# Layer norm, causal rotary attention and 2:4-sparse gated FFN, eight cores

A Trainium2 kernel in raw Bass for eight cores, and a series of changes to it. Each change is traced through the code, then its result is given.

Each of eight cores takes half the query blocks of one batch element, normalizes all its tokens, and runs rotary causal attention, the output projection, a gated FFN whose hidden values are thinned to the two largest squares of four, and out = Silu(down) * projection + x. Five engine programs (sync, tensor, scalar, vector, gpsimd) are written by hand over one SBUF arena and eight PSUM banks, and named semaphores alone order them. GpSimd streams and casts 256 weight pieces of 128 by 2048 through ringA (six slots) and then ringB (nine slots), and waits in `wait_piece_free` before it reloads a slot. Attention runs in 129 windows in which scores, softmax, transposes, the value product and the next group's projections are interleaved. The down projection accumulates 64 weight pieces against 64 hT tiles into eight banks, which ScalarE, VectorE and the sync queue drain through the four g4 buffers.

## The inputs

The reference program's inputs, by name, type and shape, before any split over the cores:

~~~text
L0_attn_x: float32 [4, 2048, 2048]
L0_attn_w_atten: float32 [6144, 2048]
L0_attn_w_proj: float32 [2048, 2048]
L0_ffn_w_gate: float32 [2048, 8192]
L0_ffn_w_up: float32 [2048, 8192]
L0_ffn_w_down: float32 [8192, 2048]
~~~

## The kernel

This version passes the check below.

~~~python
import numpy as np
import ml_dtypes
from contextlib import ExitStack
import concourse.bass as bass
import concourse.mybir as mybir
from concourse.bass_utils import run_bass_kernel_spmd
F32 = mybir.dt.float32
BF16 = mybir.dt.bfloat16
ALU = mybir.AluOpType
AF = mybir.ActivationFunctionType
B, T, C, H, D, I = 4, 2048, 2048, 16, 128, 8192
NF = C // 128
OWN = T // 2
NB = OWN // 128
NW = H * NB
NG = H // 2
NLN = T // 128
NGB = I // 512
NGU = 8 * NGB
NA = 6 * NG
NPIECE = NA + 16 + NGU + 64
NRA, NRB = 6, 9
SCALE = float(1.0 / np.sqrt(128.0))
LN_EPS = 1e-5
class Arena:
    def __init__(self, ap, cols):
        self.ap = ap
        self.cols = cols
        self.ptr = 0
        self.marks = []
    def alloc(self, f32cols, dtype=F32):
        f32cols = int(f32cols)
        a = self.ptr
        assert a + f32cols <= self.cols, f"arena overflow {a}+{f32cols}>{self.cols}"
        self.ptr = a + f32cols
        v = self.ap[:, a:a + f32cols]
        if dtype == BF16:
            v = v.bitcast(BF16)
        return v
    def mark(self):
        self.marks.append(self.ptr)
    def release(self):
        self.ptr = self.marks.pop()
SEMS = [
    "dID", "dMK", "dRC", "dRS", "v_const",
    "dX0", "dX1", "dX2", "dX3", "v_bs", "v_ba", "a_ln", "a_rs", "v_nx", "p_xt", "a_xe",
    *[f"dA{i}" for i in range(6)], *[f"dB{i}" for i in range(9)],
    "p_u", "a_u", "dSW0", "dSW1", "v_t1", "v_t2", "v_ro",
    "p_s", "v_mx", "v_nm", "a_ex", "v_rc", "v_nr", "p_t", "p_t1", "v_te", "a_te", "p_pv", "a_y",
    "p_pj", "a_se", "dS0", "dS1", "dS2", "dS3",
    "p_gt", "p_up", "a_si", "v_h", "a_hq", "a_hb", "v_ch",
    "dSP0", "dSP1", "dHR0", "dHR1", "dHR2", "dHR3",
    "p_dp", "p_dg", "a_g", "dSI0", "dSI1", "dSI2", "dXI0", "dXI1", "dXI2",
    "v_c1", "v_c2", "dOUT0", "dOUT1", "dOUT2", "dOUT3",
]
def unit_table():
    units = []
    for tt in range(4):
        units += [(0, "k", 0, tt)] + [(0, "q", 0, tt)] * (tt < 2)
        units += [(0, "k", 1, tt)] + [(0, "q", 1, tt)] * (tt < 2)
        units += [(0, "v", 0, 2 * tt), (0, "v", 0, 2 * tt + 1)]
    for g in range(1, NG):
        units += [(g, "k", 0, tt) for tt in range(4)] + [(g, "q", 0, tt) for tt in range(2)]
        units += [(g, "v", 0, i) for i in range(8)]
        units += [(g, "k", 1, tt) for tt in range(4)] + [(g, "q", 1, tt) for tt in range(2)]
    return units
UNITS = unit_table()
ROPE_NO = {}
for _u, (_g, _kind, _h, _t) in enumerate(UNITS):
    if _kind != "v":
        ROPE_NO[_u] = len(ROPE_NO)
ROPE_UNIT = {r: u for u, r in ROPE_NO.items()}
PIECE_OF = {("k", 0): 0, ("q", 0): 1, ("k", 1): 4, ("q", 1): 5}
def last_unit_of_piece(n):
    g, role = n // 6, n % 6
    best = 0
    for u, (ug, kind, h2, _) in enumerate(UNITS):
        if ug == g and (role in (2, 3) if kind == "v" else PIECE_OF[kind, h2] == role):
            best = u
    return best
LAST_UNIT = [last_unit_of_piece(n) for n in range(NA)]
STEPS = [17, 18, 19, 20, 20, 21, 22, 23]
def second_batches(w):
    return 4 * ((w + 1) // NB) + max(0, (w + 1) % NB - 4)
def cut(first, last):
    out = []
    while first < last:
        u = first // 16
        to = min(last, 16 * u + 16)
        out.append((20 + u, first - 16 * u, to - 16 * u))
        first = to
    return out
def window_table():
    rows = []
    pos = 0
    for w in range(NW + 1):
        pv = (w - 3) // 2 if w % 2 == 1 and w >= 3 else None
        if w // 16 < NG - 1:
            n = STEPS[w % NB]
            a = 0 if pv is not None else 3
            parts = (cut(pos, pos + a), cut(pos + a, pos + n))
            pos += n
        else:
            parts = ([], [])
        rows.append((pv, parts))
    return rows
WINDOWS = window_table()
DOWN = [(fc, q) for fc in range(4) for q in (0, 1)] + [(fc, q) for fc in range(4) for q in (2, 3)]
DOWN += [(fc, q) for fc in range(4, NF) for q in range(4)]
def ended(part):
    return [u for u, _, to in part if to == 16]
def ln_tables():
    units = [0] * 4
    for tt in range(3):
        n = 6 if tt < 2 else 4
        units += [6 * min(tt, 2) + (n * (i + 1)) // 4 for i in range(4)]
    ropes = [0] + [sum(1 for u in ROPE_NO if u < units[i - 1]) for i in range(1, NLN)]
    return units, ropes
LN_UNITS, LN_ROPES = ln_tables()
LEAVE_EARLY = [ended(WINDOWS[w][1][0]) for w in range(NW + 1)]
LEAVE_LATE = [ended(WINDOWS[w][1][1]) for w in range(NW + 1)]
def build_nc():
    nc = bass.Bass("TRN2", target_bir_lowering=False)
    xN = nc.dram_tensor("xN", [T, C], F32, kind="ExternalInput").ap()
    xT = nc.dram_tensor("xT", [C, OWN], F32, kind="ExternalInput").ap()
    wqkv = nc.dram_tensor("wqkv", [NA, 128, 2048], F32, kind="ExternalInput").ap()
    wp = nc.dram_tensor("wp", [16, 128, 2048], F32, kind="ExternalInput").ap()
    wgu = nc.dram_tensor("wgu", [NGU, 128, 2048], F32, kind="ExternalInput").ap()
    wd = nc.dram_tensor("wd", [64, 128, 2048], F32, kind="ExternalInput").ap()
    ropeC = nc.dram_tensor("ropeC", [128, T], F32, kind="ExternalInput").ap()
    ropeS = nc.dram_tensor("ropeS", [128, T], F32, kind="ExternalInput").ap()
    ident = nc.dram_tensor("ident", [128, 128], BF16, kind="ExternalInput").ap()
    mask = nc.dram_tensor("mask", [128, 256], BF16, kind="ExternalInput").ap()
    out = nc.dram_tensor("out", [C, OWN], F32, kind="ExternalOutput").ap()
    d_s = nc.dram_tensor("d_s", [C, OWN], F32).ap()
    d_hT = nc.dram_tensor("d_hT", [128, 32 * OWN], BF16).ap()
    st = ExitStack()
    ARENA_COLS = 49088
    arena_t = st.enter_context(nc.sbuf_tensor("arena", [128, ARENA_COLS], F32))
    A = Arena(arena_t.ap(), ARENA_COLS)
    KB = 256
    eps_c = A.alloc(1)
    bst = [A.alloc(24) for _ in range(2)]
    bmv = [A.alloc(2) for _ in range(2)]
    rs = [A.alloc(1) for _ in range(2)]
    mx = [A.alloc(1) for _ in range(2)]
    nm = [A.alloc(1) for _ in range(2)]
    den = [A.alloc(1) for _ in range(2)]
    rc = [A.alloc(1) for _ in range(2)]
    assert A.ptr <= KB
    A.ptr = KB
    xn_h = [A.alloc(32 * KB, BF16) for _ in range(2)]
    xnv = [v[:].rearrange("p (c x) -> p c x", x=OWN) for v in xn_h]
    RING = A.ptr
    ringA = [A.alloc(4 * KB, BF16) for _ in range(NRA)]
    YALL = A.ptr
    y_all = A.alloc(32 * KB, BF16)
    yav = y_all[:].rearrange("p (c x) -> p c x", x=OWN)
    ATT = A.ptr
    kh = [A.alloc(4 * KB, BF16) for _ in range(3)]
    khv = [v[:].rearrange("p (j o x) -> p j o x", o=2, x=128) for v in kh]
    qh = [A.alloc(2 * KB, BF16) for _ in range(3)]
    vg = [A.alloc(8 * KB, BF16) for _ in range(2)]
    vgv = [v[:].rearrange("p (j o d) -> p j o d", o=2, d=256) for v in vg]
    PEXP = A.ptr
    pexp = A.alloc(8 * KB)
    pbf = A.alloc(4 * KB, BF16)
    pT = A.alloc(8 * KB, BF16)
    pTv = pT[:].rearrange("p (k x) -> p k x", x=256)
    ROPE = A.ptr
    rcos = A.alloc(4 * KB, BF16)
    rsin = A.alloc(4 * KB, BF16)
    raw = [A.alloc(KB, BF16) for _ in range(2)]
    xsw = [A.alloc(KB, BF16) for _ in range(2)]
    t1 = A.alloc(2 * KB)
    t2 = A.alloc(2 * KB)
    mk_sb = A.alloc(128, BF16)
    id_sb = A.alloc(64, BF16)
    A.ptr = YALL
    x_nat = [A.alloc(8 * KB) for _ in range(4)]
    A.ptr = PEXP
    xb = [A.alloc(4 * KB, BF16) for _ in range(2)]
    A.ptr = ROPE
    ringB = ringA + [A.alloc(4 * KB, BF16) for _ in range(NRB - NRA)]
    A.ptr = KB + 32 * KB
    hT = [A.alloc(2 * KB, BF16) for _ in range(16)]
    A.ptr = YALL
    hT += [A.alloc(2 * KB, BF16) for _ in range(16)]
    hT_res = [A.ap[:, a:a + 32 * KB].bitcast(BF16).rearrange("p (c x) -> p c x", x=OWN)
              for a in (KB + 32 * KB, YALL)]
    A.ptr = ATT
    q_sb = [A.alloc(8 * KB) for _ in range(2)]
    hbf = [A.alloc(4 * KB, BF16) for _ in range(2)]
    hi = A.alloc(4 * KB)
    lo = A.alloc(4 * KB)
    h_sb = [A.alloc(2 * KB) for _ in range(2)]
    sg = [A.alloc(2 * KB) for _ in range(2)]
    SPILL = A.ptr
    hspill = [A.alloc(4 * KB, BF16) for _ in range(2)]
    A.ptr = SPILL
    s_stage = [A.alloc(2 * KB) for _ in range(4)]
    qv = [v[:].rearrange("p (r x) -> p r x", x=512) for v in q_sb]
    hbv = [v[:].rearrange("p (r x) -> p r x", x=512) for v in hbf]
    hiv = hi[:].rearrange("p (r x) -> p r x", x=512)
    lov = lo[:].rearrange("p (r x) -> p r x", x=512)
    mkv = lo[:].bitcast(BF16).rearrange("p (r x) -> p r x", x=512)
    hspv = [v[:].rearrange("p (r x) -> p r x", x=512) for v in hspill]
    A.ptr = KB
    hT += [A.alloc(2 * KB, BF16) for _ in range(16)]
    A.ptr = ATT
    hT += [A.alloc(2 * KB, BF16) for _ in range(16)]
    hT_mid = A.ap[:, KB:KB + 32 * KB].bitcast(BF16)
    hT_hi = A.ap[:, ATT:ATT + 32 * KB].bitcast(BF16)
    g4 = [A.alloc(2 * KB) for _ in range(4)]
    s_in = [A.alloc(2 * KB) for _ in range(3)]
    x_in = [A.alloc(2 * KB) for _ in range(3)]
    assert A.ptr <= ROPE
    nc.const_aps.register(F32, LN_EPS, eps_c[:, 0:1])
    psum = st.enter_context(nc.psum_tensor("ps", [128, 8 * 512], F32)).ap()
    ps = [psum[:, i * 512:(i + 1) * 512] for i in range(8)]
    psX = [v[:].bitcast(BF16).rearrange("p (c x) -> p c x", x=128) for v in ps]
    S = {name: st.enter_context(nc.semaphore(name)) for name in SEMS}
    def wait_piece(e, n):
        if n < NA:
            e.wait_ge(S[f"dA{n % NRA}"], 16 * (n // NRA + 1))
        else:
            e.wait_ge(S[f"dB{(n - NA) % NRB}"], 16 * ((n - NA) // NRB + 1))
    def wait_piece_free(e, n):
        if n < NA:
            e.wait_ge(S["p_u"], LAST_UNIT[n] + 1)
        elif n < NA + 16:
            e.wait_ge(S["p_pj"], 2 * (n - NA) + 2)
        elif n < NA + 16 + NGU:
            e.wait_ge(S["p_up"], 2 * ((n - NA - 16) // 2) + 2)
        else:
            fc, q = DOWN[n - NA - 16 - NGU]
            if q == 3:
                e.wait_ge(S["p_dg"], 2 * fc + 2)
            else:
                e.wait_ge(S["p_dp"], sum(1 for d in DOWN[:n - NA - 16 - NGU + 1] if d[1] != 3))
    def prog_sync(e):
        e.dma_start(out=id_sb[:], in_=ident[:]).then_inc(S["dID"], 16)
        e.dma_start(out=mk_sb[:], in_=mask[:]).then_inc(S["dMK"], 16)
        def swap(r):
            e.wait_ge(S["a_u"], ROPE_UNIT[r] + 1)
            if r >= 2:
                e.wait_ge(S["v_t2"], r - 1)
            e.dma_start(out=xsw[r % 2][0:64, :], in_=raw[r % 2][64:128, :]).then_inc(S[f"dSW{r % 2}"], 16)
            e.dma_start(out=xsw[r % 2][64:128, :], in_=raw[r % 2][0:64, :]).then_inc(S[f"dSW{r % 2}"], 16)
        r = 0
        for i in range(NLN):
            if i >= 4:
                while r < LN_ROPES[i - 4]:
                    swap(r)
                    r += 1
                e.wait_ge(S["v_nx"], i - 3)
            e.dma_start(out=x_nat[i % 4][:], in_=xN[i * 128:(i + 1) * 128, :]).then_inc(S[f"dX{i % 4}"], 16)
        while r < len(ROPE_NO):
            swap(r)
            r += 1
        for k in range(32):
            fc, half = k // 2, k % 2
            e.wait_ge(S["a_se"], k + 1)
            e.dma_start(out=d_s[fc * 128:(fc + 1) * 128, half * 512:(half + 1) * 512],
                        in_=s_stage[k % 4][:]).then_inc(S[f"dS{k % 4}"], 16)
        d_hTv = d_hT[:].rearrange("p (c x) -> p c x", x=OWN)
        for w in range(16):
            gb, half = 8 + w // 2, w % 2
            e.wait_ge(S["v_ch"], 7 * (2 * gb + half) + 7)
            e.dma_start(out=d_hTv[:, 4 * (gb - 8):4 * (gb - 8) + 4, half * 512:(half + 1) * 512],
                        in_=hspv[w % 2]).then_inc(S[f"dSP{w % 2}"], 16)
        e.wait_ge(S["p_up"], 128)
        for i in range(4):
            e.wait_ge(S["dSP0"], 16 * (2 * i + 2))
            e.wait_ge(S["dSP1"], 16 * (2 * i + 2))
            dst = hT_mid if i < 2 else hT_hi
            e.dma_start(out=dst[:, (i % 2) * 8 * OWN:(i % 2 + 1) * 8 * OWN],
                        in_=d_hT[:, i * 8 * OWN:(i + 1) * 8 * OWN]).then_inc(S[f"dHR{i}"], 16)
        def load_sx(k):
            fc, half, b = k // 2, k % 2, k % 3
            rows = slice(fc * 128, (fc + 1) * 128)
            cols = slice(half * 512, (half + 1) * 512)
            if k >= 3:
                e.wait_ge(S["v_c2"], k - 2)
            e.dma_start(out=s_in[b], in_=d_s[rows, cols]).then_inc(S[f"dSI{b}"], 16)
            e.dma_start(out=x_in[b], in_=xT[rows, cols]).then_inc(S[f"dXI{b}"], 16)
        for j in range(4):
            e.wait_ge(S[f"dS{j}"], 16 * 8)
        load_sx(0)
        load_sx(1)
        load_sx(2)
        for k in range(2 * NF):
            fc, half = k // 2, k % 2
            e.wait_ge(S["v_c2"], k + 1)
            e.dma_start(out=out[fc * 128:(fc + 1) * 128, half * 512:(half + 1) * 512],
                        in_=g4[k % 4][:]).then_inc(S[f"dOUT{k % 4}"], 16)
            if k + 3 < 2 * NF:
                load_sx(k + 3)
    def prog_tensor(e):
        def steps(part):
            for u, s0, s1 in part:
                g, kind, h2, tile = UNITS[u]
                bank = ps[4 + u % 2]
                if s0 == 0 and u >= 2:
                    e.wait_ge(S["a_u"], u - 1)
                if kind == "v":
                    if s0 == 0:
                        wait_piece(e, 6 * g + 2)
                        wait_piece(e, 6 * g + 3)
                    wv = [ringA[(6 * g + 2 + i) % NRA][:].rearrange("p (c d) -> p c d", d=256) for i in range(2)]
                    for mi in range(2 * s0, 2 * s1):
                        tc, f = 2 * tile + mi // NF, mi % NF
                        if g == 0 and f == 0:
                            e.wait_ge(S["a_xe"], 2 * (tc + 1))
                        mm = e.matmul(bank[:, (mi // NF) * 256:(mi // NF + 1) * 256],
                                      xnv[tc // 8][:, f, (tc % 8) * 128:(tc % 8 + 1) * 128],
                                      wv[f // 8][:, f % 8, :], start=(f == 0), stop=(f == NF - 1))
                else:
                    n = 6 * g + PIECE_OF[kind, h2]
                    if s0 == 0:
                        wait_piece(e, n)
                        if g == 0:
                            e.wait_ge(S["a_xe"], 8 * (tile + 1))
                    w = ringA[n % NRA][:].rearrange("p (c d) -> p c d", d=128)
                    for f in range(s0, s1):
                        mm = e.matmul(bank[:], w[:, f, :],
                                      xnv[tile // 2][:, f, (tile % 2) * 512:(tile % 2 + 1) * 512],
                                      start=(f == 0), stop=(f == NF - 1))
                if s1 == 16:
                    mm.then_inc(S["p_u"])
        def turn_x(i):
            e.wait_ge(S["v_nx"], i + 1)
            for b in range(2):
                if i >= 2:
                    e.wait_ge(S["a_xe"], 2 * (i - 2) + b + 1)
                for c in range(8):
                    mm = e.transpose(psX[2 * (i % 2) + b][:, c, :],
                                     xb[i % 2][:, (8 * b + c) * 128:(8 * b + c + 1) * 128], id_sb[:])
                mm.then_inc(S["p_xt"])
        def turn_p(w):
            n = 2 * (w % NB + 1)
            e.wait_ge(S["v_nr"], w + 1)
            if w:
                e.wait_ge(S["v_te"], w)
            for k in range(min(8, n)):
                mm = e.transpose(psX[6][:, k, :], pbf[:, k * 128:(k + 1) * 128], id_sb[:])
            mm.then_inc(S["p_t"])
            if n > 8:
                if second_batches(w - 1):
                    e.wait_ge(S["a_te"], second_batches(w - 1))
                e.wait_ge(S["a_y"], w // 2 if w % 2 == 0 else (w - 1) // 2)
                for k in range(8, n):
                    mm = e.transpose(psX[7][:, k - 8, :], pbf[:, k * 128:(k + 1) * 128], id_sb[:])
                mm.then_inc(S["p_t1"])
        def values(pair):
            h, jj = pair // 4, pair % 4
            e.wait_ge(S["v_te"], 2 * pair + 2)
            if second_batches(2 * pair + 1):
                e.wait_ge(S["a_te"], second_batches(2 * pair + 1))
            if pair:
                e.wait_ge(S["a_y"], pair)
            bank = ps[7]
            v = vg[(h // 2) % 2]
            last = 4 * jj + 3
            for k in range(last + 1):
                x0 = 0 if k < 4 * jj + 2 else 128
                mm = e.matmul(bank[:, x0:256], v[:, k * 256 + (h % 2) * 128:k * 256 + (h % 2 + 1) * 128],
                              pTv[:, k, x0:256], start=(k == 0), stop=(k == last))
            mm.then_inc(S["p_pv"])
        e.wait_ge(S["dID"], 16)
        u = 0
        for i in range(4):
            turn_x(i)
        for tt in range(3):
            n = 6 if tt < 2 else 4
            for i in range(4):
                to = u + (n * (i + 1)) // 4
                while u < 6 * min(tt, 2) + (n * (i + 1)) // 4:
                    steps([(u, 0, 16)])
                    u += 1
                turn_x(4 * tt + 4 + i)
        while u < 20:
            steps([(u, 0, 16)])
            u += 1
        e.wait_ge(S["dMK"], 16)
        for w, (pv, parts) in enumerate(WINDOWS):
            if w < NW:
                h, j = w // NB, w % NB
                if j == 0:
                    need = [r for r, un in ROPE_UNIT.items() if UNITS[un][0] == h // 2 and UNITS[un][2] == h % 2]
                    e.wait_ge(S["v_ro"], max(need) + 1)
                if w == 0:
                    e.wait_ge(S["a_xe"], 2 * NLN)
                else:
                    e.wait_ge(S["a_ex"], w)
                ncol = 256 * (j + 1)
                for c0 in range(0, ncol, 512):
                    c1 = min(c0 + 512, ncol)
                    mm = e.matmul(psum[:, c0:c1], qh[h % 3][:, j * 128:(j + 1) * 128], kh[h % 3][:, c0:c1],
                                  start=True, stop=(c1 != ncol))
                e.matmul(psum[:, ncol - 256:ncol], id_sb[:], mk_sb[:], start=False, stop=True).then_inc(S["p_s"])
            if pv is not None:
                values(pv)
            steps(parts[0])
            if w:
                turn_p(w - 1)
            steps(parts[1])
        values(NW // 2 - 1)
        for k in range(32):
            f, half = k // 2, k % 2
            wait_piece(e, NA + f)
            if k >= 4:
                e.wait_ge(S["a_se"], k - 3)
            else:
                e.wait_ge(S["a_y"], NW // 2)
            w = ringB[f % NRB][:].rearrange("p (c d) -> p c d", d=128)
            for yc in range(NF):
                mm = e.matmul(ps[4 + k % 4][:], w[:, yc, :], yav[:, yc, half * 512:(half + 1) * 512],
                              start=(yc == 0), stop=(yc == NF - 1))
            mm.then_inc(S["p_pj"])
        for m in range(2 * 4 * NGB):
            half, p = m % 2, m % 3
            for up in range(2):
                n = NA + 16 + 2 * (m // 2) + up
                wait_piece(e, n)
                if m >= 3:
                    e.wait_ge(S["v_h" if up else "a_si"], m - 2)
                elif m == 2:
                    e.wait_ge(S["a_se"], 32)
                w = ringB[(n - NA) % NRB][:].rearrange("p (c d) -> p c d", d=128)
                for f in range(NF):
                    mm = e.matmul(ps[2 * p + up][:], w[:, f, :],
                                  xnv[0][:, f, half * 512:(half + 1) * 512],
                                  start=(f == 0), stop=(f == NF - 1))
                mm.then_inc(S["p_up" if up else "p_gt"])
        for n, (fc, q) in enumerate(DOWN):
            pc = NA + 16 + NGU + n
            wait_piece(e, pc)
            if n == 0:
                e.wait_ge(S["v_ch"], 7 * 16)
                e.wait_ge(S["a_si"], 128)
                e.wait_ge(S["v_h"], 128)
            if fc == 0 and q >= 2:
                e.wait_ge(S[f"dHR{2 * q - 4}"], 16)
                e.wait_ge(S[f"dHR{2 * q - 3}"], 16)
            w = ringB[(pc - NA) % NRB][:].rearrange("p (c d) -> p c d", d=128)
            for half in range(2):
                if fc >= 4 and q == 0:
                    e.wait_ge(S["a_g"], 2 * (fc - 4) + half + 1)
                for j in range(16):
                    mm = e.matmul(ps[2 * (fc % 4) + half][:], w[:, j, :],
                                  hT[16 * q + j][:, half * 512:(half + 1) * 512],
                                  start=(q == 0 and j == 0), stop=(q == 3 and j == 15))
                if q == 3:
                    mm.then_inc(S["p_dg"])
            if q != 3:
                mm.then_inc(S["p_dp"])
    def prog_scalar(e):
        def leave(u):
            g, kind, h2, tile = UNITS[u]
            e.wait_ge(S["p_u"], u + 1)
            if kind == "v":
                tc = 2 * tile
                if g >= 2:
                    e.wait_ge(S["p_pv"], 8 * (g - 1))
                e.copy(vgv[g % 2][:, tc % 8:tc % 8 + 2, tc // 8, :],
                       ps[4 + u % 2][:].rearrange("p (t d) -> p t d", d=256)).then_inc(S["a_u"])
            else:
                r = ROPE_NO[u]
                if r >= 2:
                    e.wait_ge(S["v_t1"], r - 1)
                    e.wait_ge(S[f"dSW{r % 2}"], 32 * (r // 2))
                e.copy(raw[r % 2][:], ps[4 + u % 2][:]).then_inc(S["a_u"])
        def leave_p(w):
            e.wait_ge(S["p_t1"], second_batches(w))
            if w // 2:
                e.wait_ge(S["p_pv"], w // 2)
            n = 2 * (w % NB + 1) - 8
            e.copy(pTv[:, 8:8 + n, (w % 2) * 128:(w % 2 + 1) * 128], psX[7][:, 0:n, :]).then_inc(S["a_te"])
        def leave_y(pair):
            h, jj = pair // 4, pair % 4
            e.wait_ge(S["p_pv"], pair + 1)
            e.copy(yav[:, h, jj * 256:(jj + 1) * 256],
                   ps[7][:, 0:256]).then_inc(S["a_y"])
        e.wait_ge(S["v_const"], 1)
        u = 0
        for i in range(NLN):
            e.wait_ge(S["v_ba"], i + 1)
            if i >= 2:
                e.wait_ge(S["v_nx"], i - 1)
            e.activation(rs[i % 2][:], bmv[i % 2][:, 1:2], AF.Ln, bias=LN_EPS).then_inc(S["a_ln"])
            e.wait_ge(S["a_ln"], i + 1)
            e.activation(rs[i % 2][:], rs[i % 2][:], AF.Exp, scale=-0.5).then_inc(S["a_rs"])
            while u < LN_UNITS[i]:
                leave(u)
                u += 1
            for b in range(2):
                e.wait_ge(S["p_xt"], 2 * i + b + 1)
                e.copy(xnv[i // 8][:, 8 * b:8 * b + 8, (i % 8) * 128:(i % 8 + 1) * 128],
                       psX[2 * (i % 2) + b]).then_inc(S["a_xe"])
        while u < 20:
            leave(u)
            u += 1
        for w, (pv, parts) in enumerate(WINDOWS):
            if pv is not None:
                leave_y(pv)
            for u in LEAVE_EARLY[w]:
                leave(u)
            if w < NW:
                ncol = 256 * (w % NB + 1)
                e.wait_ge(S["v_nm"], w + 1)
                if w:
                    e.wait_ge(S["v_nr"], w)
                if w >= 2:
                    e.wait_ge(S["v_rc"], w - 1)
                e.activation(pexp[:, 0:ncol], psum[:, 0:ncol], AF.Exp, bias=nm[w % 2][:], scale=SCALE,
                             accum_out=den[w % 2][:]).then_inc(S["a_ex"])
            if w and (w - 1) % NB >= 4:
                leave_p(w - 1)
            for u in LEAVE_LATE[w]:
                leave(u)
        leave_y(NW // 2 - 1)
        for k in range(32):
            e.wait_ge(S["p_pj"], k + 1)
            if k >= 4:
                e.wait_ge(S[f"dS{k % 4}"], 16 * (k // 4))
            e.copy(s_stage[k % 4][:], ps[4 + k % 4][:]).then_inc(S["a_se"])
        for m in range(2 * 4 * NGB):
            gb, r, half = m // 8, (m // 2) % 4, m % 2
            e.wait_ge(S["p_gt"], m + 1)
            if m >= 2:
                e.wait_ge(S["v_h"], m - 1)
            e.activation(sg[m % 2][:], ps[2 * (m % 3)][:], AF.Silu).then_inc(S["a_si"])
            e.wait_ge(S["v_h"], m + 1)
            if gb:
                e.wait_ge(S["v_ch"], 7 * (2 * (gb - 1) + half) + 7)
            e.activation(qv[half][:, r, :], h_sb[m % 2][:], AF.Square).then_inc(S["a_hq"])
            e.copy(hbv[half][:, r, :], h_sb[m % 2][:]).then_inc(S["a_hb"])
        e.wait_ge(S["v_ch"], 7 * 2 * NGB)
        for k in range(2 * NF):
            e.wait_ge(S["p_dg"], k + 1)
            if k >= 4:
                e.wait_ge(S[f"dOUT{k % 4}"], 16 * (k // 4))
            e.activation(g4[k % 4][:], ps[k % 8][:], AF.Silu).then_inc(S["a_g"])
    def prog_vector(e):
        def rope(r):
            g, kind, h2, tile = UNITS[ROPE_UNIT[r]]
            h = 2 * g + h2
            cols = slice(tile * 512, (tile + 1) * 512)
            if r == 0:
                e.wait_ge(S["dRC"], 16)
                e.wait_ge(S["dRS"], 16)
            else:
                e.wait_ge(S["v_ro"], r)
            e.wait_ge(S["a_u"], ROPE_UNIT[r] + 1)
            e.tensor_tensor(t1[:], raw[r % 2][:], rcos[:, cols], ALU.mult).then_inc(S["v_t1"])
            e.wait_ge(S[f"dSW{r % 2}"], 32 * (r // 2 + 1))
            e.tensor_tensor(t2[:], xsw[r % 2][:], rsin[:, cols], ALU.mult).then_inc(S["v_t2"])
            if h >= 3:
                e.wait_ge(S["p_s"], NB * (h - 2))
            if kind == "k":
                o, j = tile // 2, 4 * (tile % 2)
                dst = khv[h % 3][:, j:j + 4, o, :]
            else:
                dst = qh[h % 3][:, cols].rearrange("p (j x) -> p j x", x=128)
            e.wait_ge(S["v_t1"], r + 1)
            e.wait_ge(S["v_t2"], r + 1)
            e.tensor_tensor(dst, t1[:].rearrange("p (j x) -> p j x", x=128),
                            t2[:].rearrange("p (j x) -> p j x", x=128), ALU.add).then_inc(S["v_ro"])
        def leave_p(w):
            e.wait_ge(S["p_t"], w + 1)
            if w // 2:
                e.wait_ge(S["p_pv"], w // 2)
            n = min(8, 2 * (w % NB + 1))
            e.tensor_copy(pTv[:, 0:n, (w % 2) * 128:(w % 2 + 1) * 128], psX[6][:, 0:n, :]).then_inc(S["v_te"])
        e.memset(eps_c[:, 0:1], LN_EPS).then_inc(S["v_const"])
        r = 0
        for i in range(NLN):
            e.wait_ge(S[f"dX{i % 4}"], 16 * (i // 4 + 1))
            if i >= 2:
                e.wait_ge(S["v_ba"], i - 1)
            for k in range(4):
                e.bn_stats(bst[i % 2][:, 6 * k:6 * k + 6],
                           x_nat[i % 4][:, 512 * k:512 * (k + 1)]).then_inc(S["v_bs"])
            e.wait_ge(S["v_bs"], 4 * i + 4)
            if i >= 2:
                e.wait_ge(S["v_nx"], i - 1)
                e.wait_ge(S["a_ln"], i - 1)
            e.bn_aggr(bmv[i % 2][:], bst[i % 2][:]).then_inc(S["v_ba"])
            while r < LN_ROPES[i]:
                rope(r)
                r += 1
            e.wait_ge(S["v_ba"], i + 1)
            e.wait_ge(S["a_rs"], i + 1)
            if i >= 2:
                e.wait_ge(S["p_xt"], 2 * (i - 2) + 2)
            e.tensor_scalar(xb[i % 2][:], x_nat[i % 4][:], bmv[i % 2][:, 0:1], rs[i % 2][:, 0:1],
                            ALU.subtract, ALU.mult).then_inc(S["v_nx"])
        while r < 12:
            rope(r)
            r += 1
        for w, (pv, parts) in enumerate(WINDOWS):
            if w:
                b, ncol = (w - 1) % 2, 256 * ((w - 1) % NB + 1)
                e.wait_ge(S["a_ex"], w)
                if w >= 3:
                    e.wait_ge(S["v_nr"], w - 2)
                e.reciprocal(rc[b][:], den[b][:]).then_inc(S["v_rc"])
                e.wait_ge(S["v_rc"], w)
                if w >= 2:
                    e.wait_ge(S["p_t"], w - 1)
                    if (w - 2) % NB >= 4:
                        e.wait_ge(S["p_t1"], second_batches(w - 2))
                e.tensor_scalar_mul(pbf[:, 0:ncol], pexp[:, 0:ncol], rc[b][:, 0:1]).then_inc(S["v_nr"])
            if w < NW:
                b, ncol = w % 2, 256 * (w % NB + 1)
                e.wait_ge(S["p_s"], w + 1)
                if w >= 2:
                    e.wait_ge(S["v_nm"], w - 1)
                e.tensor_reduce(mx[b][:], psum[:, 0:ncol], mybir.AxisListType.X, ALU.max).then_inc(S["v_mx"])
                e.wait_ge(S["v_mx"], w + 1)
                if w >= 2:
                    e.wait_ge(S["a_ex"], w - 1)
                e.tensor_scalar_mul(nm[b][:], mx[b][:], -SCALE).then_inc(S["v_nm"])
            if w:
                leave_p(w - 1)
                for u in LEAVE_EARLY[w - 1] + LEAVE_LATE[w - 1]:
                    if u in ROPE_NO:
                        rope(ROPE_NO[u])
        def sparsify(gb, half):
            c = 7 * (2 * gb + half)
            e.wait_ge(S["a_hb"], 8 * gb + 6 + half + 1)
            if c:
                e.wait_ge(S["v_ch"], c)
            e.tensor_tensor(hiv, qv[half][:, 0:2, :], qv[half][:, 2:4, :], ALU.max).then_inc(S["v_ch"])
            e.tensor_tensor(lov, qv[half][:, 0:2, :], qv[half][:, 2:4, :], ALU.min).then_inc(S["v_ch"])
            e.wait_ge(S["v_ch"], c + 1)
            e.tensor_tensor(hiv[:, 0, :], hiv[:, 0, :], hiv[:, 1, :], ALU.min).then_inc(S["v_ch"])
            e.wait_ge(S["v_ch"], c + 2)
            e.tensor_tensor(lov[:, 0, :], lov[:, 0, :], lov[:, 1, :], ALU.max).then_inc(S["v_ch"])
            e.wait_ge(S["v_ch"], c + 4)
            e.tensor_tensor(hiv[:, 0, :], hiv[:, 0, :], lov[:, 0, :], ALU.max).then_inc(S["v_ch"])
            e.wait_ge(S["v_ch"], c + 5)
            m2 = hiv[:, 0, :].unsqueeze(1).broadcast_to((128, 4, 512))
            e.tensor_tensor(mkv, qv[half], m2, ALU.is_ge).then_inc(S["v_ch"])
            e.wait_ge(S["v_ch"], c + 6)
            if gb < 8:
                dst = hT_res[gb // 4][:, 4 * (gb % 4):4 * (gb % 4) + 4, half * 512:(half + 1) * 512]
            else:
                w = 2 * (gb - 8) + half
                if w >= 2:
                    e.wait_ge(S[f"dSP{w % 2}"], 16 * (w // 2))
                dst = hspv[w % 2]
            e.tensor_tensor(dst, hbv[half], mkv, ALU.mult).then_inc(S["v_ch"])
        for j in range(4):
            e.wait_ge(S[f"dS{j}"], 16 * 8)
        for m in range(2 * 4 * NGB):
            e.wait_ge(S["a_si"], m + 1)
            e.wait_ge(S["p_up"], m + 1)
            if m >= 2:
                e.wait_ge(S["a_hb"], m - 1)
                e.wait_ge(S["a_hq"], m - 1)
            e.tensor_tensor(h_sb[m % 2][:], sg[m % 2][:], ps[2 * (m % 3) + 1][:], ALU.mult).then_inc(S["v_h"])
            if m % 8 == 7:
                sparsify(m // 8, 0)
            if m % 8 == 0 and m:
                sparsify(m // 8 - 1, 1)
        sparsify(NGB - 1, 1)
        for k in range(2 * NF):
            b = k % 3
            e.wait_ge(S["a_g"], k + 1)
            e.wait_ge(S[f"dSI{b}"], 16 * (k // 3 + 1))
            e.tensor_tensor(g4[k % 4][:], g4[k % 4][:], s_in[b][:], ALU.mult).then_inc(S["v_c1"])
            e.wait_ge(S["v_c1"], k + 1)
            e.wait_ge(S[f"dXI{b}"], 16 * (k // 3 + 1))
            e.tensor_tensor(g4[k % 4][:], g4[k % 4][:], x_in[b][:], ALU.add).then_inc(S["v_c2"])
        for j in range(4):
            e.wait_ge(S[f"dOUT{j}"], 16 * 8)
    def prog_gpsimd(e):
        for n in range(NPIECE):
            if n == 2:
                e.dma_start(out=rcos[:], in_=ropeC[:]).then_inc(S["dRC"], 16)
                e.dma_start(out=rsin[:], in_=ropeS[:]).then_inc(S["dRS"], 16)
            if n < NA:
                if n >= NRA:
                    wait_piece_free(e, n - NRA)
                e.dma_start(out=ringA[n % NRA][:], in_=wqkv[n]).then_inc(S[f"dA{n % NRA}"], 16)
            else:
                b = n - NA
                if b >= NRB:
                    wait_piece_free(e, n - NRB)
                elif b >= NRA:
                    e.wait_ge(S["v_ro"], len(ROPE_NO))
                else:
                    wait_piece_free(e, NA - NRA + b)
                src = wp[b] if b < 16 else wgu[b - 16] if b < 16 + NGU else wd[b - 16 - NGU]
                e.dma_start(out=ringB[b % NRB][:], in_=src).then_inc(S[f"dB{b % NRB}"], 16)
    with nc.Block() as block:
        block.sync(prog_sync)
        block.tensor(prog_tensor)
        block.scalar(prog_scalar)
        block.vector(prog_vector)
        block.gpsimd(prog_gpsimd)
    st.close()
    return nc
def _host_stage(x_full, w_atten, w_proj, w_gate, w_up, w_down):
    turn = np.concatenate([np.arange(0, D, 2), np.arange(1, D, 2)])
    wq = w_atten[0:C].reshape(H, D, NF, 128)[:, turn].transpose(0, 3, 2, 1).reshape(H, 128, 2048)
    wk = w_atten[C:2 * C].reshape(H, D, NF, 128)[:, turn].transpose(0, 3, 2, 1).reshape(H, 128, 2048)
    wv = w_atten[2 * C:3 * C].reshape(NG, 256, 2, 8, 128).transpose(0, 2, 4, 3, 1).reshape(NG, 2, 128, 2048)
    wqkv = np.ascontiguousarray(np.stack(
        [wk[0::2], wq[0::2], wv[:, 0], wv[:, 1], wk[1::2], wq[1::2]], axis=1)).reshape(NA, 128, 2048)
    wpp = np.ascontiguousarray(w_proj.reshape(16, 128, NF, 128).transpose(0, 3, 2, 1)).reshape(16, 128, 2048)
    wg6 = np.stack([w_gate, w_up]).reshape(2, NF, 128, NGB, 128, 4)
    wgu = np.ascontiguousarray(wg6.transpose(3, 5, 0, 2, 1, 4)).reshape(NGU, 128, 2048)
    wd6 = w_down.reshape(4, 4, 128, 4, NF, 128)
    order = np.array([4 * fc + q for fc, q in DOWN])
    wdp = wd6.transpose(4, 0, 2, 1, 3, 5).reshape(64, 128, 2048)[order]
    ident = np.eye(128, dtype=ml_dtypes.bfloat16)
    theta = 1.0 / 10000.0 ** (np.arange(0, D, 2, dtype=np.float64) / D)
    in_maps = []
    for core in range(8):
        b, p = core // 2, core % 2
        blocks = [2 * j + p for j in range(8)] + [2 * j + 1 - p for j in range(8)]
        perm = np.concatenate([np.arange(128 * g, 128 * g + 128) for g in blocks])
        xNc = np.ascontiguousarray(x_full[b][perm])
        xTc = np.ascontiguousarray(x_full[b][perm[:OWN]].T)
        ang = np.outer(theta, perm.astype(np.float64))
        ropeCc = np.concatenate([np.cos(ang), np.cos(ang)]).astype(np.float32)
        ropeSc = np.concatenate([-np.sin(ang), np.sin(ang)]).astype(np.float32)
        mk = np.zeros((128, 256), dtype=np.float32)
        mk[:, 0:128] = np.where(np.tril(np.ones((128, 128), dtype=bool)), np.float32(0.0), np.float32(-1e30))
        if p == 0:
            mk[:, 128:256] = -1e30
        in_maps.append({
            "xN": xNc, "xT": xTc,
            "wqkv": wqkv, "wp": wpp,
            "wgu": wgu, "wd": wdp,
            "ropeC": ropeCc, "ropeS": ropeSc,
            "ident": ident,
            "mask": mk.astype(ml_dtypes.bfloat16),
        })
    return in_maps
def kernel(L0_attn_x, L0_attn_w_atten, L0_attn_w_proj,
           L0_ffn_w_gate, L0_ffn_w_up, L0_ffn_w_down):
    x = np.asarray(L0_attn_x, dtype=np.float32)
    in_maps = _host_stage(x, np.asarray(L0_attn_w_atten, np.float32),
                          np.asarray(L0_attn_w_proj, np.float32),
                          np.asarray(L0_ffn_w_gate, np.float32),
                          np.asarray(L0_ffn_w_up, np.float32),
                          np.asarray(L0_ffn_w_down, np.float32))
    nc = build_nc()
    res = run_bass_kernel_spmd(nc, in_maps, core_ids=list(range(8)))
    outf = np.empty((B, T, C), dtype=np.float32)
    for core in range(8):
        b, p = core // 2, core % 2
        oc = np.asarray(res.results[core]["out"])
        for j in range(8):
            gb = 2 * j + p
            outf[b, gb * 128:(gb + 1) * 128, :] = oc[:, j * 128:(j + 1) * 128].T
    return outf
~~~

## The check

Each version is built for the chip and then run in the instruction-level simulator with its race detector on. The run must end, and the outputs must be finite and agree with the reference within bounds. A version can fail by a data race (a PSUM bank conflict among them), a semaphore race, a deadlock, NaN or inf, wrong values, a read of memory that it has not written, or a refusal by the build. The simulator fills memory that was never written with NaN and refuses most reads of bytes that still belong to an earlier tile.

## Change 1, to the kernel above

This one passes the check and is taken as given; some later changes start from it.

~~~diff
--- before.py
+++ after.py
@@ -537,11 +537,13 @@
             e.activation(qv[half][:, r, :], h_sb[m % 2][:], AF.Square).then_inc(S["a_hq"])
             e.copy(hbv[half][:, r, :], h_sb[m % 2][:]).then_inc(S["a_hb"])
         e.wait_ge(S["v_ch"], 7 * 2 * NGB)
-        for k in range(2 * NF):
-            e.wait_ge(S["p_dg"], k + 1)
-            if k >= 4:
-                e.wait_ge(S[f"dOUT{k % 4}"], 16 * (k // 4))
-            e.activation(g4[k % 4][:], ps[k % 8][:], AF.Silu).then_inc(S["a_g"])
+        for n in range(64):
+            if n % 16 == 15:
+                for k in range(8 * (n // 16), 8 * (n // 16) + 8):
+                    e.wait_ge(S["p_dg"], k + 1)
+                    if k >= 4:
+                        e.wait_ge(S[f"dOUT{k % 4}"], 16 * (k // 4))
+                    e.activation(g4[k % 4][:], ps[k % 8][:], AF.Silu).then_inc(S["a_g"])
     def prog_vector(e):
         def rope(r):
             g, kind, h2, tile = UNITS[ROPE_UNIT[r]]
~~~

## Change 2, to the kernel above

~~~diff
--- before.py
+++ after.py
@@ -713,9 +713,8 @@
     wpp = np.ascontiguousarray(w_proj.reshape(16, 128, NF, 128).transpose(0, 3, 2, 1)).reshape(16, 128, 2048)
     wg6 = np.stack([w_gate, w_up]).reshape(2, NF, 128, NGB, 128, 4)
     wgu = np.ascontiguousarray(wg6.transpose(3, 5, 0, 2, 1, 4)).reshape(NGU, 128, 2048)
-    wd6 = w_down.reshape(4, 4, 128, 4, NF, 128)
-    order = np.array([4 * fc + q for fc, q in DOWN])
-    wdp = wd6.transpose(4, 0, 2, 1, 3, 5).reshape(64, 128, 2048)[order]
+    wd5 = w_down.reshape(NGB, 128, 4, 4, 512)
+    wdp = np.ascontiguousarray(wd5.transpose(3, 0, 1, 2, 4)).reshape(64, 128, 2048)
     ident = np.eye(128, dtype=ml_dtypes.bfloat16)
     theta = 1.0 / 10000.0 ** (np.arange(0, D, 2, dtype=np.float64) / D)
     in_maps = []
~~~

The host packs w_down into wd pieces by 512-column group and 512-row block instead of by 128-column block in DOWN order. Two things are to be checked: whether piece n of wdp holds the rows and output columns that prog_tensor assigns to DOWN[n], and whether each 128-column slice w[:, j, :] carries the weights that match hT[16 * q + j] partition by partition.

`wd5` splits a row of w_down into block of 512, partition and r, and a column into group and 512. After `transpose(3, 0, 1, 2, 4)` piece n holds row block n % 16 and column group n // 16, so piece 0 is rows 0–511 and columns 0–511. prog_tensor treats it as DOWN[0] = (0, 0), which means rows 0–2047 in hT[0] to hT[15] and columns 0–127 in ps[0] and ps[1]. Piece 1 holds rows 512–1023, while DOWN[1] = (0, 1) means rows 2048–4095.

prog_tensor still views the piece with `d=128`, so w[:, j, :] of piece 0 is r = j // 4 with the 128 columns from 128 * (j % 4). hT[4 * gb + r] holds row 512 * gb + 4 * p + r on partition p. At j = 1 the slice carries r = 0, columns 128–255, and is multiplied with hT[1], where r is 1; the sum goes to output columns 0–127.

Each piece is still 128 by 2048, so the build, DMAs and waits are unaffected. The outputs are finite and wrong.

Verdict: it gives wrong values.

Result: the version gave wrong values.

~~~text
output 0 (4, 2048, 2048): relative error 1.140e-01 (under 2e-2 is asked for); farthest at (2, 0, 695): -4.859328269958496 for 0.9682417511940002
~~~

## Change 3, on top of change 1

~~~diff
--- before.py
+++ after.py
@@ -233,11 +233,11 @@
         elif n < NA + 16 + NGU:
             e.wait_ge(S["p_up"], 2 * ((n - NA - 16) // 2) + 2)
         else:
-            fc, q = DOWN[n - NA - 16 - NGU]
-            if q == 3:
-                e.wait_ge(S["p_dg"], 2 * fc + 2)
+            fg, q = (n - NA - 16 - NGU) // 16, (n - NA - 16 - NGU) % 16
+            if q == 15:
+                e.wait_ge(S["p_dg"], 8 * (fg + 1))
             else:
-                e.wait_ge(S["p_dp"], sum(1 for d in DOWN[:n - NA - 16 - NGU + 1] if d[1] != 3))
+                e.wait_ge(S["p_dp"], 15 * fg + q + 1)
     def prog_sync(e):
         e.dma_start(out=id_sb[:], in_=ident[:]).then_inc(S["dID"], 16)
         e.dma_start(out=mk_sb[:], in_=mask[:]).then_inc(S["dMK"], 16)
@@ -277,7 +277,7 @@
             e.dma_start(out=dst[:, (i % 2) * 8 * OWN:(i % 2 + 1) * 8 * OWN],
                         in_=d_hT[:, i * 8 * OWN:(i + 1) * 8 * OWN]).then_inc(S[f"dHR{i}"], 16)
         def load_sx(k):
-            fc, half, b = k // 2, k % 2, k % 3
+            fc, half, b = 4 * (k // 8) + (k % 8) // 2, k % 2, k % 3
             rows = slice(fc * 128, (fc + 1) * 128)
             cols = slice(half * 512, (half + 1) * 512)
             if k >= 3:
@@ -290,7 +290,7 @@
         load_sx(1)
         load_sx(2)
         for k in range(2 * NF):
-            fc, half = k // 2, k % 2
+            fc, half = 4 * (k // 8) + (k % 8) // 2, k % 2
             e.wait_ge(S["v_c2"], k + 1)
             e.dma_start(out=out[fc * 128:(fc + 1) * 128, half * 512:(half + 1) * 512],
                         in_=g4[k % 4][:]).then_inc(S[f"dOUT{k % 4}"], 16)
@@ -433,28 +433,30 @@
                                   xnv[0][:, f, half * 512:(half + 1) * 512],
                                   start=(f == 0), stop=(f == NF - 1))
                 mm.then_inc(S["p_up" if up else "p_gt"])
-        for n, (fc, q) in enumerate(DOWN):
+        for n in range(64):
+            fg, q = n // 16, n % 16
             pc = NA + 16 + NGU + n
             wait_piece(e, pc)
             if n == 0:
                 e.wait_ge(S["v_ch"], 7 * 16)
-                e.wait_ge(S["a_si"], 128)
-                e.wait_ge(S["v_h"], 128)
-            if fc == 0 and q >= 2:
-                e.wait_ge(S[f"dHR{2 * q - 4}"], 16)
-                e.wait_ge(S[f"dHR{2 * q - 3}"], 16)
-            w = ringB[(pc - NA) % NRB][:].rearrange("p (c d) -> p c d", d=128)
-            for half in range(2):
-                if fc >= 4 and q == 0:
-                    e.wait_ge(S["a_g"], 2 * (fc - 4) + half + 1)
-                for j in range(16):
-                    mm = e.matmul(ps[2 * (fc % 4) + half][:], w[:, j, :],
-                                  hT[16 * q + j][:, half * 512:(half + 1) * 512],
-                                  start=(q == 0 and j == 0), stop=(q == 3 and j == 15))
-                if q == 3:
+            if fg == 0 and q >= 8 and q % 2 == 0:
+                e.wait_ge(S[f"dHR{(q - 8) // 2}"], 16)
+            w = ringB[(pc - NA) % NRB][:].rearrange("p (c d) -> p c d", d=512)
+            for bank in range(8):
+                i, half = bank // 2, bank % 2
+                if n == 0:
+                    e.wait_ge(S["a_si"], 128)
+                    e.wait_ge(S["v_h"], 128)
+                elif q == 0:
+                    e.wait_ge(S["a_g"], 8 * (fg - 1) + bank + 1)
+                for j in range(4):
+                    mm = e.matmul(ps[bank][:], w[:, j, i * 128:(i + 1) * 128],
+                                  hT[4 * q + j][:, half * 512:(half + 1) * 512],
+                                  start=(q == 0 and j == 0), stop=(q == 15 and j == 3))
+                if q == 15:
                     mm.then_inc(S["p_dg"])
-            if q != 3:
-                mm.then_inc(S["p_dp"])
+                elif bank == 7:
+                    mm.then_inc(S["p_dp"])
     def prog_scalar(e):
         def leave(u):
             g, kind, h2, tile = UNITS[u]
@@ -715,9 +717,8 @@
     wpp = np.ascontiguousarray(w_proj.reshape(16, 128, NF, 128).transpose(0, 3, 2, 1)).reshape(16, 128, 2048)
     wg6 = np.stack([w_gate, w_up]).reshape(2, NF, 128, NGB, 128, 4)
     wgu = np.ascontiguousarray(wg6.transpose(3, 5, 0, 2, 1, 4)).reshape(NGU, 128, 2048)
-    wd6 = w_down.reshape(4, 4, 128, 4, NF, 128)
-    order = np.array([4 * fc + q for fc, q in DOWN])
-    wdp = wd6.transpose(4, 0, 2, 1, 3, 5).reshape(64, 128, 2048)[order]
+    wd5 = w_down.reshape(NGB, 128, 4, 4, 512)
+    wdp = np.ascontiguousarray(wd5.transpose(3, 0, 1, 2, 4)).reshape(64, 128, 2048)
     ident = np.eye(128, dtype=ml_dtypes.bfloat16)
     theta = 1.0 / 10000.0 ** (np.arange(0, D, 2, dtype=np.float64) / D)
     in_maps = []
~~~

The down projection walks 64 pieces, each feeding all eight PSUM banks from four hT tiles, with host packing, ring waits and load_sx indices rewritten accordingly. Two things are to be checked: whether the p_dp and p_dg counts in wait_piece_free match prog_tensor's increments for each ringB piece, and whether wdp's row and column order matches w[:, j, i * 128:(i + 1) * 128] and hT[4 * q + j].

Numbering the 64 down pieces by (fg, q), prog_tensor adds one to p_dp on bank 7's last matmul when q < 15, and one to p_dg on each bank's last matmul when q is 15. After a piece, p_dp stands at 15 * fg + q + 1, or p_dg at 8 * (fg + 1). `wait_piece_free` awaits exactly these numbers. The increment sits on the last matmul that reads the piece, and matmuls complete in program order, so a ringB slot is reloaded only after its reads.

Piece 16 * fg + gb of wdp holds rows 512 * gb + 4 * p + r and columns from 512 * fg, laid out as r, then 512 columns. The slice `w[:, j, i * 128:(i + 1) * 128]` is r = j, columns from 512 * fg + 128 * i, and hT[4 * q + j] holds rows 512 * q + 4 * p + j. They meet in bank 2 * i + half, which Silu reads at k = 8 * fg + bank.

In load_sx the new fc equals k // 2. dHR0 to dHR3 are awaited at q = 8, 10, 12 and 14, before hT[32], hT[40], hT[48] and hT[56].

Verdict: it passes the check.

Result: the version passed the check.

## Change 4, on top of change 1

~~~diff
--- before.py
+++ after.py
@@ -277,7 +277,7 @@
             e.dma_start(out=dst[:, (i % 2) * 8 * OWN:(i % 2 + 1) * 8 * OWN],
                         in_=d_hT[:, i * 8 * OWN:(i + 1) * 8 * OWN]).then_inc(S[f"dHR{i}"], 16)
         def load_sx(k):
-            fc, half, b = k // 2, k % 2, k % 3
+            fc, half, b = 4 * (k // 8) + (k % 8) // 2, k % 2, k % 3
             rows = slice(fc * 128, (fc + 1) * 128)
             cols = slice(half * 512, (half + 1) * 512)
             if k >= 3:
@@ -355,8 +355,8 @@
         def values(pair):
             h, jj = pair // 4, pair % 4
             e.wait_ge(S["v_te"], 2 * pair + 2)
-            if second_batches(2 * pair + 1):
-                e.wait_ge(S["a_te"], second_batches(2 * pair + 1))
+            if second_batches(2 * pair + 2):
+                e.wait_ge(S["a_te"], second_batches(2 * pair + 2))
             if pair:
                 e.wait_ge(S["a_y"], pair)
             bank = ps[7]
@@ -715,9 +715,8 @@
     wpp = np.ascontiguousarray(w_proj.reshape(16, 128, NF, 128).transpose(0, 3, 2, 1)).reshape(16, 128, 2048)
     wg6 = np.stack([w_gate, w_up]).reshape(2, NF, 128, NGB, 128, 4)
     wgu = np.ascontiguousarray(wg6.transpose(3, 5, 0, 2, 1, 4)).reshape(NGU, 128, 2048)
-    wd6 = w_down.reshape(4, 4, 128, 4, NF, 128)
-    order = np.array([4 * fc + q for fc, q in DOWN])
-    wdp = wd6.transpose(4, 0, 2, 1, 3, 5).reshape(64, 128, 2048)[order]
+    wd5 = w_down.reshape(NGB, 128, 4, 4, 512)
+    wdp = np.ascontiguousarray(wd5.transpose(3, 0, 1, 2, 4)).reshape(64, 128, 2048)
     ident = np.eye(128, dtype=ml_dtypes.bfloat16)
     theta = 1.0 / 10000.0 ** (np.arange(0, D, 2, dtype=np.float64) / D)
     in_maps = []
~~~

The change rewrites the row index in load_sx, raises the a_te count awaited in values by one window, and repacks w_down by 512-column group. Two things are to be checked: whether the a_te count that values awaits depends only on turn_p transposes issued earlier in prog_tensor, and whether each wdp piece holds the weights that the DOWN loop multiplies with hT[16 * q + j].

`second_batches(w)` counts the windows up to w whose j is 4 or more. values(0) asks for second_batches(2) = 0 and skips the wait; values(1) asks for second_batches(4) = 1. values(1) belongs to window 5, as (5 - 3) // 2 is 1. The first second batch is that of window 4, and prog_tensor issues it in turn_p(4), which in window 5 stands after `values(pv)`.

PE therefore stops in values(1) with a_te at 0. The first a_te increment is in ScalarE's leave_p(4), which in window 5 stands behind leave_y(1). leave_y(1) awaits p_pv at 2; p_pv is 1 from values(0), and the second increment is on the last matmul of values(1). Each engine waits for the other. leave_p(4) also needs p_t1 from turn_p(4), behind the stopped PE.

The packing is a second fault: w[:, 1, :] of piece 0 carries r = 0, columns 128–255, against hT[1] with r = 1. The DOWN loop follows all windows, so the stall is met first. load_sx's fc still equals k // 2.

Verdict: it deadlocks.

Result: the version deadlocked.

~~~text
DeadlockException: Deadlock detected!
simulate(): machine quiescent with 5 timeline(s) still parked — deadlock:
  Core 0: ACT waits for PE, PE waits for ACT.
  Core 0: ACT is stuck at I-15549 (EventSemaphore, just before kernel.py:483): p_pv (Sem148) is 1 and must be >= 2. PE I-1727 (Matmult, kernel.py:367) would add 1, but comes 9 instructions after I-1718, where PE is stuck; 62 more instructions would add to it.
  Core 0: PE is stuck at I-1718 (EventSemaphore, just before kernel.py:367): a_te (Sem147) is 0 and must be >= 1. ACT I-15557 (TensorCopy, kernel.py:479) would add 1, but comes 8 instructions after I-15549, where ACT is stuck; 63 more instructions would add to it.
[cut]
~~~

## Change 5, on top of change 1

~~~diff
--- before.py
+++ after.py
@@ -233,11 +233,11 @@
         elif n < NA + 16 + NGU:
             e.wait_ge(S["p_up"], 2 * ((n - NA - 16) // 2) + 2)
         else:
-            fc, q = DOWN[n - NA - 16 - NGU]
-            if q == 3:
-                e.wait_ge(S["p_dg"], 2 * fc + 2)
+            fg, q = (n - NA - 16 - NGU) // 16, (n - NA - 16 - NGU) % 16
+            if q == 15:
+                e.wait_ge(S["p_dg"], 8 * (fg + 1))
             else:
-                e.wait_ge(S["p_dp"], sum(1 for d in DOWN[:n - NA - 16 - NGU + 1] if d[1] != 3))
+                e.wait_ge(S["p_dp"], 15 * fg + q + 1)
     def prog_sync(e):
         e.dma_start(out=id_sb[:], in_=ident[:]).then_inc(S["dID"], 16)
         e.dma_start(out=mk_sb[:], in_=mask[:]).then_inc(S["dMK"], 16)
@@ -715,9 +715,8 @@
     wpp = np.ascontiguousarray(w_proj.reshape(16, 128, NF, 128).transpose(0, 3, 2, 1)).reshape(16, 128, 2048)
     wg6 = np.stack([w_gate, w_up]).reshape(2, NF, 128, NGB, 128, 4)
     wgu = np.ascontiguousarray(wg6.transpose(3, 5, 0, 2, 1, 4)).reshape(NGU, 128, 2048)
-    wd6 = w_down.reshape(4, 4, 128, 4, NF, 128)
-    order = np.array([4 * fc + q for fc, q in DOWN])
-    wdp = wd6.transpose(4, 0, 2, 1, 3, 5).reshape(64, 128, 2048)[order]
+    wd5 = w_down.reshape(NGB, 128, 4, 4, 512)
+    wdp = np.ascontiguousarray(wd5.transpose(3, 0, 1, 2, 4)).reshape(64, 128, 2048)
     ident = np.eye(128, dtype=ml_dtypes.bfloat16)
     theta = 1.0 / 10000.0 ** (np.arange(0, D, 2, dtype=np.float64) / D)
     in_maps = []
~~~

The change rewrites the down-projection waits of wait_piece_free in groups of sixteen pieces and repacks w_down by 512-column group, leaving prog_tensor's loop over DOWN in place. Two things are to be checked: whether each p_dp and p_dg count awaited is one that prog_tensor's increments reach after reading that ringB piece, and whether each wdp piece holds the weights that DOWN[n] pairs with hT[16 * q + j].

Let d number the 64 down pieces. Under DOWN, prog_tensor raises p_dp once per piece with q != 3 and p_dg twice per piece with q == 3: p_dp is 12 after the first sixteen pieces and then gains three per four. `wait_piece_free` now asks for fifteen per sixteen. GpSimd loads piece d + 9 after the count for d, so PE must reach that count by piece d + 8. For d = 34 the count is 15 * 2 + 2 + 1 = 33, reached at piece 42. For d = 35 it is 34, but DOWN[43] = (10, 3) raises only p_dg, and p_dp stays at 33.

GpSimd thus holds back piece 44, bound for ringB[8]. The next p_dp increment ends piece 44, DOWN[44] = (11, 0), and PE stops before it in wait_piece on dB8, whose next increase is that load. The circle is closed.

The packing is also wrong: w[:, 1, :] of piece 0 carries r = 0, columns 128–255, against hT[1] with r = 1. Values are compared only after a run that ends, so the stall is met first.

Verdict: it deadlocks.

Result: the version deadlocked.

~~~text
DeadlockException: Deadlock detected!
simulate(): machine quiescent with 5 timeline(s) still parked — deadlock:
  Core 0: PE waits for PL, PL waits for PE.
  Core 0: PE is stuck at I-14634 (EventSemaphore, just before kernel.py:451): dB8 (Sem130) is 320 and must be >= 336. PL I-22713 (DMACopy, kernel.py:699) would add 16, but comes 1 instruction after I-22712, where PL is stuck; 2 more instructions would add to it.
  Core 0: PL is stuck at I-22712 (EventSemaphore, just before kernel.py:699): p_dp (Sem169) is 33 and must be >= 34. PE I-14668 (Matmult, kernel.py:451) would add 1, but comes 34 instructions after I-14634, where PE is stuck; 14 more instructions would add to it.
[cut]
~~~
